# A change to a kernel

A Trainium2 kernel in raw Bass. Each change is traced through the code before it is run; then its result is given, and at the end why.

## The inputs

From the reference program:

~~~python
kernel_name = 'mk_conv_attn_hybrid_d2_conv_nchw256_r4_57004c'
~~~

The reference program's inputs, by name, type and shape:

~~~text
x: float32 [8, 64, 56, 56]
L0_conv_weight: float32 [64, 576]
L1_attn_Wq: float32 [64, 64]
L1_attn_bq: float32 [64]
L1_attn_Wk: float32 [64, 64]
L1_attn_bk: float32 [64]
L1_attn_Wv: float32 [64, 64]
L1_attn_bv: float32 [64]
L1_ffn_gate_w: float32 [64, 16]
L1_ffn_gate_b: float32 [16]
L1_ffn_w1: float32 [16, 64, 128]
L1_ffn_w2: float32 [16, 64, 128]
L1_ffn_w3: float32 [16, 128, 64]
~~~

## The kernel

This version passes the check below. Parts that the changes do not touch are left out, as marked.

~~~python
import concourse.bass as bass
from concourse import mybir
from contextlib import ExitStack
f32 = mybir.dt.float32
f32r = mybir.dt.float32r
i32 = mybir.dt.int32
u32 = mybir.dt.uint32
ALU = mybir.AluOpType
ACT = mybir.ActivationFunctionType
AX = mybir.AxisListType
BATCHES, CHANNELS, SIDE = 8, 64, 56
TOKENS = SIDE * SIDE
ROWS = 8
CHUNK = ROWS * SIDE
CHUNKS = TOKENS // CHUNK
ALL = BATCHES * CHUNKS
TILE = 112
PER = CHUNK // TILE
TILES = TOKENS // TILE
PAD = SIDE + 2
TAPS = 9
KERNEL = 3
EXPERTS, HIDDEN, TOP = 16, 128, 2
SLOTS = 128
SORTED_MOST = TOP * TOKENS // SLOTS + EXPERTS - 1
SLICE = -(-SORTED_MOST // CHUNKS)
PAIRS = SLICE // 2
SORTED_TILES = SLICE * CHUNKS
DIGIT = EXPERTS.bit_length() - 1
LAST_PAIRS = -(-(SORTED_MOST - SLICE * (CHUNKS - 1)) // 2)
ALL_PAIRS = PAIRS * (CHUNKS - 1) + LAST_PAIRS
FX_PARTS = ((0, 3), (3, PAIRS))
OCOLS = CHANNELS + 1
GN_EPS, LN_EPS = 1e-5, 1e-5
ONE = 1
ROWS_MOVED = 16 * TOP * PER
assert SLICE % 2 == 0 and TOKENS % CHUNK == 0 and 0 < LAST_PAIRS <= FX_PARTS[0][1]
LAG = {"pre": -CHUNKS, "post": 1, "experts": CHUNKS + 4}
SCATTERS = ((0,), (1, 2, 3), (4, 5, 6), (), (), (), ())
COMBINES = {5: (0, 1), 6: (2, 3), 7: (4, 5), 8: (6,)}
COMBINE_AT, COMBINED_AT = (11, 19, 22), (12, 21, 23)
LATE = ALL + 5
LAST = LATE + 2 * CHUNKS - 1
STEPS = [(2, "pre", "normed"),
         (4, "post", "attended"), (4, "post", "residual"), (4, "post", "norm2"), (4, "pre", "conv"), (4, "pre", "convolved"),
         (6, "held", "hold"), (7, "pre", "tokens"), (7, "post", "apply2"), (8, "post", "turned2"), (8, "pre", "norm1"),
         (10, "post", "gate"), (11, "post", "picked"), (12, "post", "gate_exp"), (12, "pre", "apply1"),
         (13, "post", "gates"), (14, "pre", "turned"), (21, "stats", "stats"),
         (22, "stats", "mean"), (23, "stats", "deviation"), (24, "stats", "variance"), (25, "stats", "scale")]
EXPERT_STEPS = sorted(
    (at + 5 * g, order, name, g) for g in range(PAIRS) for at, order, name in
    ((1, 1, "fx"), (3, 3, "hidden"), (3, 4, "gated"), (5, 0, "turn"), (7, 2, "down")))
NEXT_QUERIES = 0
KEYS = slice(1, CHANNELS)
MAX_FROM, MAX_TO = 2, 25
GROUP = 4
Z_AFTER = 2
PROBS = 6
SHIFT = 26
def wait_apart(engine, sem, value):
    engine.wait_ge(sem, value)
    engine.nop(nofuse=True)
def moved(count, parity):
    return (count + 1 - parity) // 2 * ROWS_MOVED
class Link:
    def __init__(self, engine, sem, start):
        self.engine, self.sem, self.start, self.count = engine, sem, start, 0
    def __call__(self, instruction, apart=False):
        instruction.then_inc(self.sem, 1)
        self.count += 1
        (wait_apart if apart else type(self.engine).wait_ge)(self.engine, self.sem, ONE + self.start + self.count)
class At:
    def __init__(self, u, c):
        self.u, self.c, self.static = u, c, isinstance(c, int)
        self.n = CHUNKS * u + c
        self.attends = 0 <= u < BATCHES
        self.ahead = self.attends and not (u == BATCHES - 1 and self.static and c == CHUNKS - 1)
        self.next_u = u + 1 if self.static and c == CHUNKS - 1 else u
        self.next_c = 0 if self.static and c == CHUNKS - 1 else c + 1
    def index(self, stage):
        return min(max(self.n - LAG[stage], 0), ALL)
    def active(self, stage):
        if stage == "held":
            return self.attends
        if stage == "stats":
            return 0 <= self.u + 2 < BATCHES
        return 0 <= self.n - LAG[stage] < ALL
    def scatters(self):
        return [CHUNKS * (self.u - 1) + c for c in SCATTERS[self.c]] if 0 <= self.u - 1 < BATCHES else []
    def combines(self):
        if self.n >= LATE:
            return [(2, ALL - 2 * CHUNKS + self.n - LATE)]
        image, place = (self.u - 3, self.c + CHUNKS) if self.c < 2 else (self.u - 2, self.c)
        chunks = COMBINES[place] if place in COMBINES and 0 <= image < BATCHES - 2 else ()
        return [(slot + 2 - len(chunks), CHUNKS * image + c) for slot, c in enumerate(chunks)]
    def stores(self):
        if self.attends:
            return [self] if self.active("experts") else []
        ends = self.n == ALL + LAG["experts"] - 1
        return [At(*divmod(n, CHUNKS)) for n in range(self.n - 1, self.n + ends) if ALL <= n < ALL + LAG["experts"]]
    def combined_before(self):
        return sum(len(At(*divmod(n, CHUNKS)).combines()) for n in range(self.n))
    def batch(self, stage):
        return (self.n - LAG[stage]) // CHUNKS
    def pair_count(self):
        return LAST_PAIRS if self.static and self.chunk("experts") == CHUNKS - 1 else PAIRS
    def pairs_before(self):
        index = self.index("experts")
        return index // CHUNKS * ALL_PAIRS + index % CHUNKS * PAIRS
    def chunk(self, stage):
        return self.index(stage) - CHUNKS * self.batch(stage)
def alone_pairs():
    bodies = [At(*divmod(n, CHUNKS)) for n in range(ALL, ALL + LAG["experts"])]
    return [(at, pair) for at in bodies for pair in range(at.pair_count())]
def expert_steps(at):
    if at.attends:
        return [(i, name, at, pair) for i, _, name, pair in EXPERT_STEPS
                if at.active("experts") and pair < at.pair_count()]
    steps, pairs = [], alone_pairs()
    here = [k for k, (mine, _) in enumerate(pairs) if mine.n == at.n]
    if here and here[-1] == len(pairs) - 1:
        here += [len(pairs) + k for k in range(3)]
    for place, k in enumerate(here):
        for name, behind in (("fx", 0), ("hidden", 1), ("gated", 1), ("down", 3), ("turn", 2)):
            if 0 <= k - behind < len(pairs):
                steps.append((1 + 4 * place, name) + pairs[k - behind])
    return steps
def iterations(engine, body):
    for n in range(-CHUNKS - 1, LAST + 1):
        body(At(*divmod(n, CHUNKS)))
def build(nc, x, conv_w, wq, bq, wk, bk, wv, bv, gate_w, gate_b, w1, w2, w3, out):
    def scratch(name, shape):
        return nc.dram_tensor(name, shape, f32, kind="Internal").ap()
    sorted_x = [scratch(f"sorted_x{p}", (2 * ALL_PAIRS * SLOTS, 2 * CHANNELS)) for p in range(2)]
    sorted_y = [scratch(f"sorted_y{p}", (2 * ALL_PAIRS * SLOTS, CHANNELS)) for p in range(2)]
    kept = scratch("kept", (ALL, TILE, PER * CHANNELS))
    x_v = x.rearrange("b c h w -> b c (h w)")
    out_v = out.rearrange("b c h w -> b c (h w)")
    ctx = ExitStack()
    with ctx:
        def sb(name, shape, dt=f32):
            return ctx.enter_context(nc.sbuf_tensor(name, shape, dt))
        def pb(name, shape, dt=f32):
            return ctx.enter_context(nc.psum_tensor(name, shape, dt))
        ident = sb("ident", [128, 128])
        pair_mean = sb("pair_mean", [128, 128])
        before = sb("before", [TILE, TILE])
        ones = sb("ones", [TILE, TILE])
        minus_half = sb("minus_half", [128, PER])
        expert_i = sb("expert_i", [TILE, EXPERTS], i32)
        expert_f = sb("expert_f", [TILE, EXPERTS])
        tile_i = sb("tile_i", [TILE, SORTED_TILES], i32)
        tile_f = sb("tile_f", [TILE, SORTED_TILES])
        not_first = sb("not_first", [TILE, EXPERTS * TILES])
        raw_w = sb("raw_w", [128, TAPS * CHANNELS])
        raw_a = sb("raw_a", [CHANNELS, 3, CHANNELS])
        wT = sb("wT", [128, 2, KERNEL, CHANNELS])
        wq_a = sb("wq_a", [CHANNELS, 2, CHANNELS])
        wk_a = sb("wk_a", [CHANNELS, 2, CHANNELS])
        wv_a = sb("wv_a", [CHANNELS, 2, CHANNELS])
        qk_hi = sb("qk_hi", [128, 128], f32r)
        qk_lo = sb("qk_lo", [128, 128], f32r)
        w_out = sb("w_out", [128, OCOLS])
        w12 = [sb(f"w12_{part}", [128, EXPERTS, 2 * HIDDEN], f32r) for part in ("hi", "lo")]
        w3s = sb("w3s", [HIDDEN, EXPERTS, CHANNELS])
        gate_s = sb("gate_s", [128, EXPERTS])
        gate_bb = sb("gate_bb", [TILE, EXPERTS])
        x_st = sb("x_st", [128, CHUNK])
        gn_stats = sb("gn_stats", [128, CHUNKS, 6])
        gn_mv = sb("gn_mv", [128, 2])
        gn_mean, gn_d, gn_q, gn_e, gn_var, gn_rstd, gn_bias = [
            sb(f"gn_{n}", [128, 1]) for n in ("mean", "d", "q", "e", "var", "rstd", "bias")]
        xh = sb("xh", [128, ROWS + 1, SIDE])
        x_now = sb("x_now", [128, CHUNK // 2])
        xg = sb("xg", [128, ROWS + 1, PAD])
        x_conv = sb("x_conv", [128, CHUNK // 2])
        tok = sb("tok", [TILE, TILES, CHANNELS])
        tok_held = sb("tok_held", [TILE, PER, CHANNELS])
        ln_s = sb("ln_s", [TILE, 4, PER])
        ln2_s = sb("ln2_s", [TILE, 4, PER])
        ln_c = sb("ln_c", [TILE, PER, CHANNELS])
        ln2_c = sb("ln2_c", [TILE, PER, CHANNELS])
        ln_q = sb("ln_q", [TILE, PER, CHANNELS])
        xn = sb("xn", [TILE, PER, 2, CHANNELS], f32r)
        k_a = [sb(f"k_a{p}", [128, TOKENS], f32r) for p in range(2)]
        v_s = [sb(f"v_s{p}", [TILE, TILES, CHANNELS]) for p in range(2)]
        q_a = sb("q_a", [128, 2, CHUNK], f32r)
        q_b = sb("q_b", [128, 2, CHUNK], f32r)
        prob = [sb(f"prob{i}", [TILE, CHUNK]) for i in range(PROBS)]
        max_part = sb("max_part", [TILE, PER, CHUNKS])
        max_neg = sb("max_neg", [TILE, PER])
        z_s = sb("z_s", [128, CHUNK])
        row_inv = sb("row_inv", [TILE, PER])
        t_now = sb("t_now", [TILE, PER, CHANNELS])
        xn2 = sb("xn2", [TILE, TILES, 2, CHANNELS], f32r)
        xn2T = sb("xn2T", [128, CHUNK])
        logit = sb("logit", [TILE, PER, EXPERTS])
        top8 = sb("top8", [TILE, PER, 8])
        top8_i = sb("top8_i", [TILE, PER, 8], u32)
        top_f = sb("top_f", [TILE, PER, TOP])
        pick1 = sb("pick1", [TILE, EXPERTS, TILES])
        pick2 = sb("pick2", [TILE, EXPERTS, TILES])
        gates = sb("gates", [TILE, 4, 2, TILES])
        gate_d = sb("gate_d", [TILE, PER])
        gate_e = sb("gate_e", [TILE, PER])
        picks = sb("picks", [TILE, EXPERTS, TILES])
        in_tile = sb("in_tile", [TILE, EXPERTS, TILES])
        upto = sb("upto", [TILE, EXPERTS, TILES])
        total_i = sb("total_i", [TILE, EXPERTS], i32)
        padded = sb("padded", [TILE, EXPERTS])
        run_end = sb("run_end", [TILE, EXPERTS])
        run_start = sb("run_start", [TILE, EXPERTS])
        tile_expert_f = sb("tile_expert_f", [TILE, SORTED_TILES])
        digit = sb("digit", [TILE, SLICE])
        digits = sb("digits", [TILE, CHUNKS, SLICE])
        code_f = sb("code_f", [TILE, CHUNKS, 2])
        codes = sb("codes", [TILE, 4, CHUNKS, 2], i32)
        slot_f = sb("slot_f", [TILE, TOP, TILES])
        slot = sb("slot", [TILE, 4, TOP, TILES], u32)
        fx = sb("fx", [SLOTS, SLICE, 2, CHANNELS])
        fxT = sb("fxT", [128, 2 * SLOTS], f32r)
        th = sb("th", [SLOTS, 2, HIDDEN])
        up = sb("up", [SLOTS, 2, HIDDEN])
        hid = sb("hid", [SLOTS, 2, HIDDEN])
        hidT = sb("hidT", [HIDDEN, 2 * SLOTS])
        fy = [sb(f"fy{p}", [SLOTS, SLICE, CHANNELS]) for p in range(2)]
        spare = (w3s[:].rearrange("p e c -> p (e c)"),
                 fx[:].rearrange("p t a c -> p (t a c)"))
        first_image = [at[:, half * CHUNK:(half + 1) * CHUNK] for at in spare for half in range(2)] + [z_s[:], xn2T[:], x_st[:]]
        got = [[sb(f"got{p}_{m}", [TILE, PER, CHANNELS]) for m in range(TOP)] for p in range(2)]
        tc = [sb(f"tc{p}", [TILE, PER, CHANNELS]) for p in range(2)]
        t_out = sb("t_out", [TILE, PER, 128])
        out_s = sb("out_s", [CHANNELS, CHUNK])
        ps_s = [pb(f"ps_s{i}", [128, 512]) for i in range(2)]
        ps_m = [pb(f"ps_m{i}", [128, 512]) for i in range(2)]
        ps_o = pb("ps_o", [128, 512])
        ps_x = pb("ps_x", [128, 512])
        ps_y = pb("ps_y", [128, 512])
        ps_z = pb("ps_z", [128, 512])
        started = ctx.enter_context(nc.semaphore("started"))
        names = """weights_in w12_in w_twice wt_done wt_ready aug_link aug_ready qk_prod_done qk_hi_ready qk_ready consts pool_chain
            w12_link w12_ready image_in w3_in x_st_in stats_done gn_link gn_mean_ready gn_mean_done gn_dev_ready gn_var_done
            gn_var_ready gn_rstd_ready gn_scale_ready xh_in xg_ready border_ready
            conv_done xconv_ready tt_done tok_ready ln_link ln_var ln_rstd xn_link xn_ready xt_done
            q_done q_ready k_ready
            qa_ready max_done max_red maxneg_ready shiftT_done shift_ready s_done p_ready pv_done
            z_ready outp_done o_link o_used t_out_dma
            ln2_link r_var r_rstd xn2_link r_xn_ready r_t_done r_t_ready logit_done r_link gates_link logit_used gate_d_ready gate_e_ready
            gate_ready picks_ready total_done total_ready rank_done rank_ready rt_link slots_ready experts_ready
            held zeroed scattered0 scattered1 fx_a_in fx_b_in fx_t_done fxT_ready h_done th_ready f_link hid_ready ht_done
            ht_ready y_done fy_ready fy_out0 fy_out1 gathered0 gathered1 tc_in0 tc_in1 c_link c_ready c_t_done out_ready
            stored""".split()
        s = {n: ctx.enter_context(nc.semaphore(n)) for n in names}
        block = ctx.enter_context(nc.Block())
        def cols(c):
            return bass.ds(c * CHUNK, CHUNK)
        def tiles(c):
            return bass.ds(c * PER, PER)
        def wide(ap, shape):
            return ap.to_broadcast(shape)
        def halo(at, half):
            return slice(1 if at.c == 0 and half == 0 else 0, ROWS if at.c == CHUNKS - 1 and half == 1 else ROWS + 1)
        def edges(n):
            return n // CHUNKS * 2 + (1 if n % CHUNKS < CHUNKS - 1 else 2)
        @block.sync
        def _(sp):
# ... lines 267 to 281 left out
            def load_halo(b, c, count):
                wait_apart(sp, s["xconv_ready"], ONE + count)
                for half in range(2):
                    rows = halo(At(b - 1, c), half)
                    first = c * ROWS - 1 + half + rows.start
                    sp.dma_start(xh[64 * half:64 * half + 64, rows, :].rearrange("p h w -> p (h w)"),
                                 x_v[b, :, bass.ds(first * SIDE, (rows.stop - rows.start) * SIDE)])\
                        .then_inc(s["xh_in"], 16)
                for half in range(2):
                    sp.dma_start(x_now[64 * half:64 * half + 64, :],
                                 x_v[b, :, bass.ds(c * CHUNK + half * (CHUNK // 2), CHUNK // 2)]).then_inc(s["xh_in"], 16)
            def load_slice(at, part):
                nxt = At(at.next_u, at.next_c) if at.static else None
                active, b, c, count = (at.active("experts"), at.batch("experts"), at.chunk("experts") + 1, PAIRS) \
                    if nxt is None else \
                    (nxt.active("experts"), nxt.batch("experts"), nxt.chunk("experts"), nxt.pair_count())
                first, last = FX_PARTS[part]
                if active and first < count:
                    if part == 0:
                        for parity in range(2):
                            wait_apart(sp, s[f"scattered{parity}"], moved((b + 1) * CHUNKS, parity))
                    if at.active("experts"):
                        wait_apart(sp, s["fx_t_done"], ONE + at.pairs_before() + min(last, at.pair_count()))
                    last = min(last, count)
                    sp.dma_start(fx[:, 2 * first:2 * last, :, :].rearrange("p t a c -> p t (a c)"),
                                 sorted_x[b % 2][bass.ds((c * SLICE + 2 * first) * SLOTS, 2 * (last - first) * SLOTS)]
                                 .rearrange("(t p) c -> p t c", p=SLOTS)).then_inc((s["fx_a_in"], s["fx_b_in"])[part], 16)
            def store_out(k):
                wait_apart(sp, s["out_ready"], ONE + k + 1)
                sp.dma_start(out_v[k // CHUNKS, :, cols(k % CHUNKS)], out_s[:]).then_inc(s["stored"], 16)
            def body(at, following=None):
                if at.active("stats") and at.u > -2:
                    n = at.n + 2 * CHUNKS
                    wait_apart(sp, s["stats_done"], ONE + n)
                    for half in range(2):
                        sp.dma_start(x_st[64 * half:64 * half + 64, :], x_v[at.u + 2, :, cols(at.c)])\
                            .then_inc(s["x_st_in"], 16)
                for _, k in at.combines():
                    if k >= 1:
                        wait_apart(sp, s["c_ready"], ONE + k - 1)
                    sp.dma_start(tc[k % 2][:].rearrange("p a c -> p (a c)"),
                                 kept[bass.ds(k, 1)].rearrange("a p c -> (a p) c")).then_inc(s[f"tc_in{k % 2}"], 16)
                if at.u == -2:
                    sp.wait_ge(s["stats_done"], ONE + CHUNKS)
                    sp.dma_start(w3s[:], w3.rearrange("e h c -> h e c")).then_inc(s["w3_in"], 16)
                    load_halo(0, 0, 0)
                if at.u == -1:
                    for pair in [at.c, at.c + 1] if at.static and at.c == CHUNKS - 1 else [at.c]:
                        wait_apart(sp, s["w12_ready"], ONE + pair)
                        for half in range(2):
                            for m, w in enumerate((w1, w2)):
                                sp.dma_start((th, up)[m][64 * half:64 * half + 64],
                                             w[bass.ds(pair * 2, 2)].rearrange("e c h -> c e h")).then_inc(s["w12_in"], 16)
                if at.active("post"):
                    r = at.index("post")
                    wait_apart(sp, s["o_used"], ONE + r + 1)
                    sp.dma_start(kept[bass.ds(r, 1)].rearrange("a p c -> (a p) c"),
                                 t_now[:].rearrange("p a c -> p (a c)")).then_inc(s["t_out_dma"], 16)
                if at.active("pre") and following is not None:
                    b, c = following
                    load_halo(b, c, at.index("pre") + 1)
                load_slice(at, 0)
                load_slice(at, 1)
                for _, k in at.combines():
                    store_out(k)
                for mine in at.stores():
                    e, b, many = mine.index("experts"), mine.batch("experts"), 2 * mine.pair_count()
                    wait_apart(sp, s["fy_ready"], ONE + mine.pairs_before() + mine.pair_count())
                    if b >= 2:
                        for parity in range(2):
                            wait_apart(sp, s[f"gathered{parity}"], moved((b - 1) * CHUNKS, parity))
                    sp.dma_start(sorted_y[b % 2][bass.ds(mine.chunk("experts") * (SLICE * SLOTS), many * SLOTS)]
                                 .rearrange("(t p) c -> p t c", p=SLOTS), fy[e % 2][:, 0:many, :]).then_inc(s[f"fy_out{e % 2}"], 16)
            for n in range(-CHUNKS - 1, LAST + 1):
                at, nxt = [At(*divmod(m, CHUNKS)) for m in (n, n + 1)]
                body(at, (nxt.u + 1, nxt.c) if n >= -CHUNKS and nxt.u + 1 < BATCHES else None)
            sp.wait_ge(s["stored"], ONE + 16 * ALL)
        @block.gpsimd
        def _(pool):
            g = nc.gpsimd
            for n in names:
                if n not in ("zeroed", "scattered0", "scattered1", "gathered0", "gathered1"):
                    g.sem_inc(s[n], 1)
            g.sem_inc(started, 1)
            pool.wait_ge(started, 1)
            chain = Link(pool, s["pool_chain"], 0)
            chain(g.memset(ident[:], 0.0))
            chain(g.affine_select(out=ident[:], in_=ident[:], compare_op=ALU.not_equal, fill=1.0, base=0,
                                  pattern=[[-1, 128]], channel_multiplier=1))
            chain(g.memset(pair_mean[:], 0.5))
            pm = pair_mean[:].rearrange("p (j k) -> p j k", k=2)
            chain(g.affine_select(out=pm, in_=pm, compare_op=ALU.is_ge, fill=0.0, base=0,
                                  pattern=[[-2, 64], [0, 2]], channel_multiplier=1))
            chain(g.affine_select(out=pm, in_=pm, compare_op=ALU.is_ge, fill=0.0, base=1,
                                  pattern=[[2, 64], [0, 2]], channel_multiplier=-1))
            chain(g.memset(ones[:], 1.0))
            chain(g.affine_select(out=before[:], in_=ones[:], compare_op=ALU.is_gt, fill=0.0, base=0,
                                  pattern=[[1, TILE]], channel_multiplier=-1))
            chain(g.memset(minus_half[:], -0.5))
            for first, last in FX_PARTS:
                for j in range(2 * (last - first)):
                    chain(g.memset(digit[:, 2 * first + j:2 * first + j + 1], float(EXPERTS ** j)))
            chain(g.iota(expert_i[:], pattern=[[1, EXPERTS]], base=0, channel_multiplier=0))
            chain(g.iota(tile_i[:], pattern=[[SLOTS, SORTED_TILES]], base=0, channel_multiplier=0))
            chain(g.tensor_copy(expert_f[:], expert_i[:]))
            chain(g.tensor_copy(tile_f[:], tile_i[:]))
            chain(g.memset(not_first[:], 1.0))
            chain(g.memset(not_first[:].rearrange("p (e t) -> p e t", t=TILES)[:, :, 0:1], 0.0))
            chain(g.memset(xg[:], 0.0))
            for p in range(2):
                chain(g.memset(v_s[p][:, :, 0:1], 1.0))
            chain(g.memset(xn[:, :, :, 0:1].bitcast(f32), 1.0))
            chain(g.memset(wq_a[:, 1, 0:1], 0.0))
            chain(g.memset(wk_a[:, 0, 0:1], 0.0))
            chain(g.memset(w_out[:], 0.0))
            for half in range(2):
                chain(g.memset(w_out[64 * half:64 * half + 1, CHANNELS:OCOLS], 1.0))
            chain(g.memset(t_out[:, :, CHANNELS:128], 0.0))
            chain(g.memset(fy[0][:], 0.0))
            g.memset(gn_q[:], 0.0).then_inc(s["consts"], 1)
            for p in range(2):
                for c in range(CHUNKS):
                    many = min(SLICE, 2 * ALL_PAIRS - c * SLICE)
                    for half in range(2):
                        g.dma_start(sorted_x[p][c * SLICE * SLOTS:(c * SLICE + many) * SLOTS, half * CHANNELS:(half + 1) * CHANNELS]
                                    .rearrange("(t p) c -> p t c", p=SLOTS), fy[0][:, 0:many, :])\
                            .then_inc(s["zeroed"], 16)
            pool.wait_ge(s["zeroed"], 4 * 16 * CHUNKS)
            def scatter(m):
                b, c = divmod(m, CHUNKS)
                wait_apart(pool, s["slots_ready"], ONE + b + 1)
                if m >= 2:
                    wait_apart(pool, s[f"scattered{m % 2}"], m // 2 * ROWS_MOVED)
                wait_apart(pool, s["r_xn_ready"], ONE + m + 1)
                if b >= 2:
                    wait_apart(pool, s["fx_a_in"], ONE + (b - 1) * CHUNKS * 16)
                    wait_apart(pool, s["fx_b_in"], ONE + (b - 1) * (CHUNKS - 1) * 16)
                for j in range(c * PER, (c + 1) * PER):
                    for k in range(TOP):
                        g.indirect_dma_start(
                            out=sorted_x[b % 2], out_offset=bass.IndirectOffsetOnAxis(ap=slot[:, b % 4, k, j:j + 1], axis=0),
                            in_=xn2[:, j, :, :].bitcast(f32).rearrange("p a c -> p (a c)"), in_offset=None).then_inc(s[f"scattered{m % 2}"], 16)
            def gather(k):
                b, c = divmod(k, CHUNKS)
                for parity in range(2):
                    wait_apart(pool, s[f"fy_out{parity}"], ONE + ((b + 1) * CHUNKS + 1 - parity) // 2 * 16)
                if k >= 1:
                    wait_apart(pool, s["c_ready"], ONE + k - 1)
                wait_apart(pool, s["slots_ready"], ONE + b + 1)
                for j in range(PER):
                    tile = c * PER + j
                    for m in range(TOP):
                        g.indirect_dma_start(
                            out=got[k % 2][m][:, j, :], out_offset=None, in_=sorted_y[b % 2],
                            in_offset=bass.IndirectOffsetOnAxis(ap=slot[:, b % 4, m, tile:tile + 1], axis=0)).then_inc(s[f"gathered{k % 2}"], 16)
            def norm1(at):
                wait_apart(pool, s["ln_var"], ONE + at.index("pre") + 1)
                g.tensor_tensor(ln_s[:, 3, :], ln_s[:, 2, :], minus_half[0:TILE, :], ALU.pow).then_inc(s["ln_rstd"], 1)
            def norm2(at):
                wait_apart(pool, s["r_var"], ONE + at.index("post") + 1)
                g.tensor_tensor(ln2_s[:, 3, :], ln2_s[:, 2, :], minus_half[0:TILE, :], ALU.pow).then_inc(s["r_rstd"], 1)
            def body(at):
                early = at.scatters() if at.c else []
                early = early[:1] if at.attends else early
                for m in early:
                    scatter(m)
                if at.active("post"):
                    norm2(at)
                if at.active("pre"):
                    norm1(at)
                for _, k in at.combines():
                    gather(k)
                for m in at.scatters()[len(early):]:
                    scatter(m)
                if at.active("stats") and at.static and at.c == CHUNKS - 1:
                    wait_apart(pool, s["gn_var_ready"], ONE + at.u + 3)
                    g.tensor_tensor(gn_rstd[:], gn_var[:], minus_half[:, 0:1], ALU.pow).then_inc(s["gn_rstd_ready"], 1)
            iterations(pool, body)
        @block.scalar
        def _(act):
            a = nc.scalar
            act.wait_ge(started, 1)
            def normed(at):
                n = at.index("pre")
                act.wait_ge(s["gn_scale_ready"], ONE + at.batch("pre") + 1)
                act.wait_ge(s["xh_in"], ONE + (n + 1) * 64)
                act.wait_ge(s["conv_done"], ONE + n)
                parts = [(slice(64 * half, 64 * half + 64), halo(at, half)) for half in range(2)] \
                    if at.c in (0, CHUNKS - 1) else [(slice(0, 128), slice(0, ROWS + 1))]
                for here, rows in parts:
                    last = a.activation(xg[here, rows, 1:1 + SIDE], xh[here, rows, :], ACT.Identity,
                                        bias=gn_bias[here, :], scale=gn_rstd[here, :])
                last.then_inc(s["xg_ready"], 1)
            def hold(at):
                wait_apart(act, s["o_used"], ONE + at.n)
                a.activation(tok_held[:], tok[:, tiles(at.c), :], ACT.Copy).then_inc(s["held"], 1)
            def tokens(at):
                n = at.index("pre")
                if at.attends:
                    act.wait_ge(s["held"], ONE + at.n + 1)
                wait_apart(act, s["tt_done"], ONE + n + 1)
                a.activation(tok[:, tiles(at.c), :].rearrange("p (h j) c -> p h j c", h=2),
                             ps_y[0:TILE, 0:PER * CHANNELS].rearrange("p (j h c) -> p h j c", j=2, h=2), ACT.Copy)\
                    .then_inc(s["tok_ready"], 1)
            def turned(at):
                n = at.index("pre")
                act.wait_ge(s["xt_done"], ONE + n + 1)
                a.activation(k_a[at.batch("pre") % 2][:, cols(at.c)], ps_y[:, 0:CHUNK], ACT.Copy).then_inc(s["k_ready"], 1)
            def turned2(at):
                r = at.index("post")
                act.wait_ge(s["r_t_done"], ONE + r + 1)
                act.wait_ge(s["logit_done"], ONE + r)
                a.activation(xn2T[:], ps_y[:, 0:CHUNK], ACT.Copy).then_inc(s["r_t_ready"], 1)
            def gate_exp(at):
                r = at.index("post")
                act.wait_ge(s["gate_d_ready"], ONE + r + 1)
                act.wait_ge(s["gate_ready"], ONE + r)
                a.activation(gate_e[:], gate_d[:], ACT.Exp).then_inc(s["gate_e_ready"], 1)
            def combined(k):
                act.wait_ge(s["c_t_done"], ONE + k + 1)
                act.wait_ge(s["stored"], ONE + k * 16)
                a.activation(out_s[:], ps_y[0:CHANNELS, 0:CHUNK], ACT.Copy).then_inc(s["out_ready"], 1)
            def expert(at, name, pair):
                f = at.pairs_before() + pair
                if name == "fx":
                    act.wait_ge(s["fx_t_done"], ONE + f + 1)
                    act.wait_ge(s["h_done"], ONE + f)
                    a.activation(fxT[:], ps_z[:, 0:2 * SLOTS], ACT.Copy).then_inc(s["fxT_ready"], 1)
                elif name == "hidden":
                    act.wait_ge(s["h_done"], ONE + f + 1)
                    act.wait_ge(s["hid_ready"], ONE + f)
                    a.activation(th[:], (ps_x if at.attends else ps_s[f % 2])[:].rearrange("p (t m h) -> p t m h", t=2, m=2)[:, :, 0, :],
                                 ACT.Tanh, scale=0.5).then_inc(s["th_ready"], 1)
                elif name == "turn":
                    act.wait_ge(s["ht_done"], ONE + f + 1)
                    act.wait_ge(s["y_done"], ONE + f)
                    a.activation(hidT[:], (ps_z if at.attends else ps_m[0])[:, 0:2 * SLOTS], ACT.Copy).then_inc(s["ht_ready"], 1)
                elif name == "down":
                    act.wait_ge(s["y_done"], ONE + f + 1)
                    if pair == 0:
                        act.wait_ge(s[f"fy_out{at.index('experts') % 2}"], ONE + at.index("experts") // 2 * 16)
                    a.activation(fy[at.index("experts") % 2][:, 2 * pair:2 * pair + 2, :],
                                 (ps_x if at.attends else ps_m[1])[:, 0:2 * CHANNELS].rearrange("p (t c) -> p t c", c=CHANNELS),
                                 ACT.Copy, scale=0.5).then_inc(s["fy_ready"], 1)
            events = {"normed": normed, "hold": hold, "tokens": tokens, "turned": turned,
                      "turned2": turned2, "gate_exp": gate_exp}
            def next_queries(n):
                act.wait_ge(s["q_done"], ONE + n + 1)
                a.activation(q_a[:, bass.ds(n % 2, 1), :].rearrange("p a c -> p (a c)"), ps_y[:, 0:CHUNK], ACT.Copy)\
                    .then_inc(s["qa_ready"], 1)
            def next_shift(n):
                wait_apart(act, s["shiftT_done"], ONE + n + 1)
                a.activation(q_a[0:1, bass.ds(n % 2, 1), :].rearrange("p a c -> p (a c)"), ps_y[0:1, 0:CHUNK], ACT.Copy)\
                    .then_inc(s["shift_ready"], 1)
            def body(at):
                experts = expert_steps(at)
                for i in range(TILES):
                    if at.attends:
                        act.wait_ge(s["s_done"], ONE + at.n * TILES + (i + 1))
                        a.activation(prob[(at.n * TILES + i) % PROBS][:], ps_s[i % 2][0:TILE, 0:CHUNK], ACT.Exp).then_inc(s["p_ready"], 1)
                    if i == Z_AFTER and at.active("post"):
                        act.wait_ge(s["pv_done"], ONE + at.index("post") * TILES + TILES)
                        act.wait_ge(s["outp_done"], ONE + at.index("post"))
                        a.activation(z_s[:], ps_o[:, 0:CHUNK], ACT.Copy).then_inc(s["z_ready"], 1)
                    for step, stage, name in STEPS:
                        if step == i and name in events and at.active(stage):
                            events[name](at)
                    for place, k in at.combines():
                        if i == COMBINED_AT[place]:
                            combined(k)
                    for step, name, mine, pair in experts:
                        if step == i:
                            expert(mine, name, pair)
                    if i == NEXT_QUERIES and at.ahead:
                        next_queries(at.n + 1)
                    if i == SHIFT and at.ahead:
                        next_shift(at.n + 1)
                if at.u == -1 and at.static and at.c == CHUNKS - 1:
                    next_queries(0)
                    next_shift(0)
            iterations(act, body)
        @block.vector
        def _(dve):
            v = nc.vector
            dve.wait_ge(started, 1)
            dve.wait_ge(s["weights_in"], ONE + 16 * 12)
            dve.wait_ge(s["consts"], ONE + 1)
            taps = raw_w[:, 0:TAPS * CHANNELS].rearrange("p (c k) -> p k c", k=TAPS)
            twice = tok[0:CHANNELS].rearrange("p t c -> p (t c)")[:, 0:6 * 128].rearrange("p (g k b c) -> p g k b c", g=2, k=KERNEL, b=2)
            minus = lambda m, many: raw_a[:, m, 0:1].to_broadcast([CHANNELS, many])
            for twin in range(2):
                v.tensor_tensor(wq_a[:, twin, KEYS], raw_a[:, 0, KEYS], minus(0, CHANNELS - 1), ALU.subtract)
                v.tensor_tensor(wk_a[:, twin, KEYS], raw_a[:, 1, KEYS], minus(1, CHANNELS - 1), ALU.subtract)
                last = v.tensor_tensor(wv_a[:, twin, KEYS], raw_a[:, 2, KEYS], minus(2, CHANNELS - 1), ALU.subtract)
            last.then_inc(s["aug_ready"], 1)
            for m in range(TAPS):
                row, at_col = m // KERNEL, m % KERNEL
                v.tensor_copy(twice[:, row // 2, at_col, 1 if row else 0, :], taps[0:CHANNELS, m, :])
            v.memset(twice[:, 1, :, 0, :], 0.0).then_inc(s["w_twice"], 1)
            dve.wait_ge(s["wt_done"], ONE + 1)
            v.tensor_copy(wT[:].rearrange("p g k c -> p (g k c)"), ps_x[:, 0:6 * CHANNELS]).then_inc(s["wt_ready"], 1)
            dve.wait_ge(s["qk_prod_done"], ONE + 1)
            v.tensor_copy(w_out[:, 0:CHANNELS], ps_y[:, 128:128 + CHANNELS])
            v.tensor_scalar(qk_hi[:], ps_y[:, 0:128], 0.125, None, ALU.mult).then_inc(s["qk_hi_ready"], 1)
            dve.wait_ge(s["qk_hi_ready"], ONE + 1)
            v.scalar_tensor_tensor(out=qk_lo[:], in0=ps_y[:, 0:128], scalar=0.125, in1=qk_hi[:].bitcast(f32),
                                   op0=ALU.mult, op1=ALU.subtract).then_inc(s["qk_ready"], 1)
            def expert_weights(pair):
                dve.wait_ge(s["w12_in"], ONE + (pair + 1) * 4 * 16)
                for m, raw in enumerate((th, up)):
                    hi, lo = [part[:, bass.ds(pair * 2, 2), m * HIDDEN:(m + 1) * HIDDEN] for part in w12]
                    v.tensor_copy(hi, raw[:]).then_inc(s["w12_link"], 1)
                    dve.wait_ge(s["w12_link"], ONE + pair * 2 + m + 1)
                    last = v.tensor_tensor(lo, raw[:], hi.bitcast(f32), ALU.subtract)
                last.then_inc(s["w12_ready"], 1)
                dve.wait_ge(s["w12_ready"], ONE + pair + 1)
            def layer_norm(link, source, var_sem, ln_c, ln_s):
                link(v.tensor_reduce(ln_s[:, 0, :], source, AX.X, ALU.add))
                link(v.tensor_scalar(ln_s[:, 1, :], ln_s[:, 0, :], 1.0 / CHANNELS, None, ALU.mult))
                link(v.tensor_tensor(ln_c[:], source, ln_s[:, 1, :].unsqueeze(2).to_broadcast([TILE, PER, CHANNELS]),
                                     ALU.subtract))
                link(v.tensor_tensor(ln_q[:], ln_c[:], ln_c[:], ALU.mult))
                link(v.tensor_reduce(ln_s[:, 1, :], ln_q[:], AX.X, ALU.add))
                v.tensor_scalar(ln_s[:, 2, :], ln_s[:, 1, :], 1.0 / CHANNELS, LN_EPS, ALU.mult, ALU.add)\
                    .then_inc(s[var_sem], 1)
            def stats(at):
                n = at.n + 2 * CHUNKS
                if at.u == -2:
                    dve.wait_ge(s["image_in"], ONE + CHUNKS * 32)
                    for c in range(CHUNKS):
                        v.bn_stats(gn_stats[:, c, :], first_image[c]).then_inc(s["stats_done"], 1)
# ... lines 613 to 615 left out
                if not (at.static and at.c == CHUNKS - 1):
                    return
                b = at.u + 2
                wait_apart(dve, s["stats_done"], ONE + (b + 1) * CHUNKS)
                v.bn_aggr(gn_mv[:], gn_stats[:].rearrange("p a b -> p (a b)")).then_inc(s["gn_mean_ready"], 1)
            def last_of_image(event):
                return lambda at: event(at.u + 2) if at.static and at.c == CHUNKS - 1 else None
            def deviation(b):
                link = Link(dve, s["gn_link"], b * 4)
                dve.wait_ge(s["gn_mean_done"], ONE + b + 1)
                link(v.tensor_copy(gn_mean[:], ps_y[:, 0:1]))
                link(v.tensor_tensor(gn_d[:], gn_mv[:, 0:1], gn_mean[:], ALU.subtract))
                link(v.tensor_tensor(gn_q[:], gn_d[:], gn_d[:], ALU.mult))
                v.tensor_tensor(gn_e[:], gn_mv[:, 1:2], gn_q[:], ALU.add).then_inc(s["gn_dev_ready"], 1)
            def scale(b):
                link = Link(dve, s["gn_link"], b * 4 + 3)
                dve.wait_ge(s["gn_var_done"], ONE + b + 1)
                v.tensor_scalar(gn_var[:], ps_y[:, 1:2], GN_EPS, None, ALU.add).then_inc(s["gn_var_ready"], 1)
                dve.wait_ge(s["gn_rstd_ready"], ONE + b + 1)
                link(v.tensor_tensor(gn_q[:], gn_mean[:], gn_rstd[:], ALU.mult))
                v.tensor_scalar(gn_bias[:], gn_q[:], -1.0, None, ALU.mult).then_inc(s["gn_scale_ready"], 1)
            def border(at):
                n = at.index("pre")
                if at.c in (0, CHUNKS - 1):
                    dve.wait_ge(s["conv_done"], ONE + n)
                    edge = xg[0:64, 0:1, :] if at.c == 0 else xg[64:128, ROWS:ROWS + 1, :]
                    v.memset(edge, 0.0).then_inc(s["border_ready"], 1)
            def conv(at):
                n = at.index("pre")
                dve.wait_ge(s["conv_done"], ONE + n + 1)
                dve.wait_ge(s["tt_done"], ONE + n)
                v.tensor_tensor(x_conv[:], ps_z[:, 0:CHUNK // 2], x_now[:], ALU.add)\
                    .then_inc(s["xconv_ready"], 1)
            def norm1(at):
                n = at.index("pre")
                dve.wait_ge(s["tok_ready"], ONE + n + 1)
                layer_norm(Link(dve, s["ln_link"], n * 5), tok[:, tiles(at.c), :], "ln_var", ln_c, ln_s)
# ... lines 653 to 663 left out
            def next_queries(n):
                dve.wait_ge(s["qa_ready"], ONE + n + 1)
                here = bass.ds(n % 2, 1)
                flat = lambda ap: ap.rearrange("p a c -> p (a c)")
                v.tensor_tensor(flat(q_b[:, here, :]), ps_y[:, 0:CHUNK], flat(q_a[:, here, :]).bitcast(f32), ALU.subtract)\
                    .then_inc(s["q_ready"], 1)
            def reduces(n, which):
                for m in which:
                    dve.wait_ge(s["max_done"], ONE + n * TILES + (m + 1))
                    v.tensor_reduce(max_part[:, m % PER, m // PER:m // PER + 1],
                                    ps_m[m % 2][0:TILE, 0:CHUNK], AX.X, ALU.max).then_inc(s["max_red"], 1)
            def max_total(n):
                dve.wait_ge(s["max_red"], ONE + (n + 1) * TILES)
                dve.wait_ge(s["shiftT_done"], ONE + n)
                v.tensor_reduce(max_neg[:], max_part[:], AX.X, ALU.max, negate=True).then_inc(s["maxneg_ready"], 1)
# ... lines 679 to 692 left out
            def norm2(at):
                r = at.index("post")
                dve.wait_ge(s["o_used"], ONE + r + 1)
                layer_norm(Link(dve, s["ln2_link"], r * 5), t_now[:], "r_var", ln2_c, ln2_s)
# ... lines 697 to 728 left out
            def gates_of(at):
                r, b, here = at.index("post"), at.batch("post"), tiles(at.chunk("post"))
                link = Link(dve, s["gates_link"], r * 2)
                dve.wait_ge(s["gate_e_ready"], ONE + r + 1)
                link(v.tensor_scalar(gate_d[:], gate_e[:], 1.0, None, ALU.add))
                link(v.reciprocal(gates[:, b % 4, 0, here], gate_d[:]))
                v.tensor_tensor(gates[:, b % 4, 1, here], gate_e[:], gates[:, b % 4, 0, here], ALU.mult)\
                    .then_inc(s["gate_ready"], 1)
            flat3 = lambda t: t[:].rearrange("p e t -> p (e t)")
            def route_pick(b):
                dve.wait_ge(s["gate_ready"], ONE + (b + 1) * CHUNKS)
                v.tensor_tensor(picks[:], pick1[:], pick2[:], ALU.add).then_inc(s["picks_ready"], 1)
            def route_total(b, link):
                dve.wait_ge(s["total_done"], ONE + b + 1)
                v.tensor_copy(flat3(in_tile), ps_y[0:TILE, 0:EXPERTS * TILES]).then_inc(s["total_ready"], 1)
                dve.wait_ge(s["total_ready"], ONE + b + 1)
            def route_rank(b, link):
                link(v.tensor_tensor_scan(flat3(upto), not_first[:], flat3(in_tile), 0.0, ALU.mult, ALU.add))
                link(v.tensor_scalar(total_i[:], upto[:, :, TILES - 1], float(SLOTS - 1), None, ALU.add))
                link(v.tensor_tensor(upto[:], upto[:], in_tile[:], ALU.subtract))
                dve.wait_ge(s["rank_done"], ONE + b + 1)
                v.tensor_tensor(flat3(upto), flat3(upto), ps_y[0:TILE, 0:EXPERTS * TILES], ALU.add).then_inc(s["rank_ready"], 1)
                dve.wait_ge(s["rank_ready"], ONE + b + 1)
            def route_runs(b, link):
                shift = SLOTS.bit_length() - 1
                link(v.tensor_scalar(total_i[:], total_i[:], shift, shift, ALU.arith_shift_right, ALU.arith_shift_left))
                link(v.tensor_copy(padded[:], total_i[:]))
                link(v.tensor_tensor_scan(run_end[:], ones[:, 0:EXPERTS], padded[:], 0.0, ALU.mult, ALU.add))
                link(v.tensor_tensor(run_start[:], run_end[:], padded[:], ALU.subtract))
            def route_start(b, link):
                link(v.tensor_tensor(upto[:], upto[:], run_start[:].unsqueeze(2).to_broadcast([TILE, EXPERTS, TILES]), ALU.add))
            def route_slot(b, link, m):
                link(v.tensor_tensor(picks[:], (pick1, pick2)[m][:], upto[:], ALU.mult))
                link(v.tensor_reduce(slot_f[:, m, :], picks[:].rearrange("p e t -> p t e"), AX.X, ALU.add))
            def route_slots(b, link):
                v.tensor_copy(slot[:, b % 4, :, :], slot_f[:]).then_inc(s["slots_ready"], 1)
                dve.wait_ge(s["slots_ready"], ONE + b + 1)
# ... lines 766 to 780 left out
            ROUTE = {15: route_total, 16: route_rank, 17: route_runs, 18: route_start, 19: lambda b, l: route_slot(b, l, 0),
# ... lines 782 to 784 left out
            def expert(at, name, pair):
                f = at.pairs_before() + pair
                if name == "gated":
                    dve.wait_ge(s["th_ready"], ONE + f + 1)
                    both = (ps_x if at.attends else ps_s[f % 2])[:].rearrange("p (t m h) -> p t m h", t=2, m=2)
                    v.scalar_tensor_tensor(out=up[:], in0=th[:], scalar=1.0, in1=both[:, :, 0, :],
                                           op0=ALU.add, op1=ALU.mult).then_inc(s["f_link"], 1)
                    dve.wait_ge(s["f_link"], ONE + f + 1)
                    dve.wait_ge(s["ht_done"], ONE + f)
                    v.tensor_tensor(hid[:], up[:], both[:, :, 1, :], ALU.mult).then_inc(s["hid_ready"], 1)
            def combine(k):
                b, c = divmod(k, CHUNKS)
                dve.wait_ge(s[f"gathered{k % 2}"], (k // 2 + 1) * ROWS_MOVED)
                dve.wait_ge(s[f"tc_in{k % 2}"], ONE + (k // 2 + 1) * 16)
# ... lines 799 to 811 left out
            def body(at):
# ... lines 813 to 817 left out
                for i in range(TILES):
# ... lines 819 to 822 left out
                    for step, stage, name in STEPS:
                        if step == i and name in events and at.active(stage):
                            events[name](at)
                    for place, k in at.combines():
                        if i == COMBINE_AT[place]:
                            combine(k)
# ... lines 829 to 849 left out
        def _(pe):
# ... lines 851 to 880 left out
            def shift(n):
                pe.wait_ge(s["maxneg_ready"], ONE + n + 1)
                for j in range(PER):
                    last = t.transpose(ps_y[:, j * TILE:(j + 1) * TILE],
                                       max_neg[:, j:j + 1].to_broadcast([TILE, 128]), ident[0:TILE, 0:TILE])
                last.then_inc(s["shiftT_done"], 1)
# ... lines 887 to 898 left out
            def weigh(n, u, first):
                if first == 0:
                    pe.wait_ge(s["z_ready"], ONE + n)
                for i in range(first, first + GROUP):
                    pe.wait_ge(s["p_ready"], ONE + n * TILES + (i + 1))
                    side = 64 * (i % 2)
                    t.matmul(ps_o[side:side + CHANNELS, 0:CHUNK], v_s[u % 2][:, i, :], prob[(n * TILES + i) % PROBS][:],
                             start=(i < 2), stop=(i >= TILES - 2)).then_inc(s["pv_done"], 1)
            class Bank:
                def __init__(self):
                    self.readers = []
                def take(self, *readers):
                    for name, count in self.readers:
                        wait_apart(pe, s[name], ONE + count)
                    self.readers = list(readers)
# ... lines 914 to 928 left out
            def tokens(at):
                n = at.index("pre")
                bank_y.take(("tok_ready", n + 1))
                wait_apart(pe, s["xconv_ready"], ONE + n + 1)
                for j in range(2):
                    last = t.transpose(ps_y[0:TILE, j * 128:(j + 1) * 128], x_conv[:, j * TILE:(j + 1) * TILE], ident[:])
                last.then_inc(s["tt_done"], 1)
            def turned(at):
                n = at.index("pre")
                bank_y.take(("k_ready", n + 1))
                pe.wait_ge(s["xn_ready"], ONE + n + 1)
                for j in range(PER):
                    last = t.transpose(ps_y[:, j * TILE:(j + 1) * TILE],
                                       xn[:, j, :, :].bitcast(f32).rearrange("p a b -> p (a b)"),
                                       ident[0:TILE, 0:TILE])
                last.then_inc(s["xt_done"], 1)
            def queries(n, u, c):
                bank_y.take(("q_ready", n + 1))
                pe.wait_ge(s["k_ready"], ONE + n + 1)
                t.matmul(ps_y[:, 0:CHUNK], qk_hi[:], k_a[u % 2][:, cols(c)], start=True, stop=False)
                t.matmul(ps_y[:, 0:CHUNK], qk_lo[:], k_a[u % 2][:, cols(c)], start=False, stop=True).then_inc(s["q_done"], 1)
            def attended(at):
                r = at.index("post")
                bank_y.take(("o_used", r + 1))
                pe.wait_ge(s["z_ready"], ONE + r + 1)
                for j in range(PER):
                    last = t.matmul(ps_y[0:TILE, j * OCOLS:(j + 1) * OCOLS], z_s[:, j * TILE:(j + 1) * TILE], w_out[:],
                                    start=True, stop=True)
                last.then_inc(s["outp_done"], 1)
            def turned2(at):
                r = at.index("post")
                bank_y.take(("r_t_ready", r + 1))
                wait_apart(pe, s["r_xn_ready"], ONE + r + 1)
                for j in range(PER):
                    last = t.transpose(ps_y[:, j * TILE:(j + 1) * TILE], xn2[:, at.chunk("post") * PER + j, :, :].bitcast(f32).rearrange("p a c -> p (a c)"), ident[0:TILE, 0:TILE])
                last.then_inc(s["r_t_done"], 1)
            def gate(at):
                r = at.index("post")
                bank_y.take(("logit_used", r + 1))
                for j in range(PER):
                    last = t.matmul(ps_y[0:TILE, j * EXPERTS:(j + 1) * EXPERTS], xn2T[:, j * TILE:(j + 1) * TILE],
                                    gate_s[:], start=True, stop=True)
                last.then_inc(s["logit_done"], 1)
            def combined(k):
                bank_y.take(("out_ready", k + 1))
                wait_apart(pe, s["c_ready"], ONE + k + 1)
                for j in range(PER):
                    last = t.transpose(ps_y[:, j * TILE:(j + 1) * TILE], t_out[:, j, :], ident[0:TILE, 0:TILE])
                last.then_inc(s["c_t_done"], 1)
            def mean(at):
                if at.static and at.c == CHUNKS - 1:
                    b = at.u + 2
                    bank_y.take(("gn_var_ready", b + 1))
                    pe.wait_ge(s["gn_mean_ready"], ONE + b + 1)
                    t.matmul(ps_y[:, 0:1], pair_mean[:], gn_mv[:, 0:1], start=True, stop=True).then_inc(s["gn_mean_done"], 1)
            def variance(at):
                if at.static and at.c == CHUNKS - 1:
                    b = at.u + 2
                    pe.wait_ge(s["gn_dev_ready"], ONE + b + 1)
                    t.matmul(ps_y[:, 1:2], pair_mean[:], gn_e[:], start=True, stop=True).then_inc(s["gn_var_done"], 1)
            flat_picks = picks[:].rearrange("p e t -> p (e t)")
            def route_total(b):
                bank_y.take(("total_ready", b + 1))
                pe.wait_ge(s["picks_ready"], ONE + b + 1)
                t.matmul(ps_y[0:TILE, 0:EXPERTS * TILES], ones[:], flat_picks, start=True, stop=True).then_inc(s["total_done"], 1)
            def route_rank(b):
                bank_y.take(("rank_ready", b + 1))
                t.matmul(ps_y[0:TILE, 0:EXPERTS * TILES], before[:], flat_picks, start=True, stop=True).then_inc(s["rank_done"], 1)
# ... lines 997 to 1046 left out
            def body(at):
                pre, post = (at.index(n) for n in ("pre", "post"))
                if at.n <= ALL:
                    bank_x.readers = [("fy_ready", at.pairs_before())]
                    bank_z.readers = [("ht_ready", at.pairs_before()), ("xconv_ready", pre)]
                if at.n == ALL:
                    for bank in bank_h:
                        bank.readers = [("p_ready", ALL * TILES)]
                    for bank in (bank_turn, bank_down):
                        bank.readers = [("max_red", ALL * TILES)]
                bank_y.readers = [] if at.attends and at.c else \
                    [("k_ready", pre), ("logit_used", post), ("out_ready", at.combined_before()),
# ... lines 1059 to 1063 left out
                for i in range(TILES):
# ... lines 1065 to 1079 left out
                    for step, stage, name in STEPS:
                        if step == i and name in events and at.active(stage):
                            events[name](at)
                    for place, k in at.combines():
                        if i == COMBINED_AT[place]:
                            combined(k)
# ... lines 1086 to 1101 left out
def max_reach(i):
    return min(TILES, max(0, -(-(i - MAX_FROM + 1) * TILES // (MAX_TO - MAX_FROM))))
INPUTS = ["x", "L0_conv_weight", "L1_attn_Wq", "L1_attn_bq", "L1_attn_Wk", "L1_attn_bk", "L1_attn_Wv", "L1_attn_bv",
          "L1_ffn_gate_w", "L1_ffn_gate_b", "L1_ffn_w1", "L1_ffn_w2", "L1_ffn_w3"]
def kernel(**inputs):
# ... lines 1107 to 1111 left out
    for name in INPUTS:
        a = np.ascontiguousarray(inputs[name])
        arrays[f"in_{name}"] = a
        args.append(nc.dram_tensor(f"in_{name}", a.shape, mybir.dt.from_np(a.dtype), kind="ExternalInput").ap())
    args.append(nc.dram_tensor("out_x", (BATCHES, CHANNELS, SIDE, SIDE), f32, kind="ExternalOutput").ap())
    build(nc, *args)
    return run_bass_kernel_spmd(nc, [arrays], core_ids=[0]).results[0]["out_x"]
~~~

## The check

Each version is built for the chip and then run in the instruction-level simulator with its race detector on. The run must end, and the outputs must be finite and agree with the reference within bounds. A version can fail by a data race, a semaphore race, a deadlock, NaN or inf, wrong values, a read of memory that it has not written, or a refusal by the build. The simulator fills memory that was never written with NaN and refuses most reads of bytes that still belong to an earlier tile.

## Change 1, to the kernel above

~~~diff
--- before.py
+++ after.py
@@ -449,7 +449,7 @@
                     norm2(at)
                 if at.active("pre"):
                     norm1(at)
-                for _, k in at.combines():
+                for _, k in At(*divmod(at.n + 1, CHUNKS)).combines():
                     gather(k)
                 for m in at.scatters()[len(early):]:
                     scatter(m)
~~~

### Trace

1. Single hunk, in the Pool `body`: the gather loop iterates `At(*divmod(at.n + 1, CHUNKS)).combines()` instead of `at.combines()`. Each body n issues the gathers that belonged to body n+1. Touched: `got[k % 2]`, `sorted_y[b % 2]`, `slot`, `gathered0/1`, and the waits on `fy_out0/1`, `c_ready`, `slots_ready`. The combine, tc-load and store loops on other engines keep `at.combines()`.

2. Constants: CHUNKS = 7, BATCHES = 8, ALL = 56, LATE = ALL + 5 = 61, LAST = 61 + 14 - 1 = 74. `iterations` runs n = -8..74. On the first trip, n = -8, `At(-1, 0)` gives image -4, so chunks is `()`. Nothing is issued.

3. Middle trip: can an early gather wait on a store that itself needs later Pool work? For image b, expert index 7b+6 runs at n = 7b+6+11 = 7(b+2)+3, and the Sync queue stores it at the end of that body. The first gathers (place 5) now sit in body 7(b+2)+4, after `norm2(at)` and `norm1(at)` of that body. The store's `fy_ready` comes from body c=3, whose Pool work precedes. No cycle there.

4. Place 6 gathers, chunks 2 and 3, now sit in body c=5. `wait_apart(pool, s["c_ready"], ONE + k - 1)` asks for combines 0 and 1, placed by `COMBINE_AT` at i = 11 and 19 of body c=5. Those combines wait on `gathered` counts issued in body c=4. They do not need Pool work behind the waiting gather.

5. Body c=6: gathers 4 and 5 wait for combines 2 and 3 at i = 11 and 19 of the same body. Behind them stands the `gn_rstd` op, which the vector engine wants in `scale` at i = 25, with `mean` at 22. Since 19 comes before 22, Pool is released in time. Body c=0 of the next image: gather 6 waits for combine 4 at i = 11, then `scatter` follows; its `slots_ready` comes from routing at i = 15 and later. That order holds too.

6. Is `got` overwritten while being read? Gather k waits until c_ready counts k-1 combines, so combine k-2, the previous user of `got[k % 2]`, has signalled. The same wait stops two same-parity gathers from mixing in `gathered{k%2}`. The combine's tail is left out, but this relation is the same in counts at any issue position. `sorted_y[b % 2]` reuse is held by the Sync waits on `gathered` with `moved((b - 1) * CHUNKS, parity)`, now met sooner. `slot[:, b % 4]` keeps four images.

7. Late part, first trip: body n=60 issues gather 42 (k = 56 - 14 + 61 - 61). It needs image 6's stores through index 48, which runs at n=59. `stores()` at n=60 returns `At(59)`, a Sync action needing expert steps that spill into body 60; scatters are over by n=58. Gather 49 lands in body 67, while index 55 is stored at n=66 through `ends`. Both are reachable.

8. Late part, last trip: body n=74 evaluates `At(75).combines()`. The branch `if self.n >= LATE: return [(2, ALL - 2 * CHUNKS + self.n - LATE)]` has no upper bound: k = 42 + 75 - 61 = 56. Body 73 already issued k = 55, the last real chunk. So `gather(56)` is an extra call, with b, c = 8, 0.

9. Its first wait, parity 0: `ONE + ((b + 1) * CHUNKS + 1 - parity) // 2 * 16` = 1 + (63 + 1)//2 * 16 = 1 + 32*16 = 513. The increments on `fy_out0` are one `sem_inc` of 1, plus 16 per store of even index e. Indices 0..55 hold 28 even ones: 1 + 448 = 449. No store comes for e ≥ 56, since `active("experts")` is false and `stores()` filters n < ALL + 11 = 67. So 449 never reaches 513.

10. Can something else release it? The `slots_ready` wait further on, ONE + 9, would also lack a source after eight images, as `route_slots` adds one per image. The indices `slot[:, 0, ...]` and `sorted_y[0]` are legal, so nothing obliges a refusal at build. The Sync queue may finish with all 56 stores, but the Pool queue is still parked inside the block, so the run cannot end.

11. Weighing: the steady-state shift looks covered by its waits, and no race or stale read appears in the printed lines. The final trip is certain on any schedule: Pool waits for `fy_out0` ≥ 513 when at most 449 can arrive. The forecast is a hang at the end of the kernel.

Verdict before the run: it deadlocks (chance of passing: 3 in 100).

### Result

The version deadlocked.

~~~text
DeadlockException: Deadlock detected!
simulate(): machine quiescent with 5 timeline(s) still parked — deadlock:
  Core 0: PL is stuck at I-6240 (EventSemaphore, just after kernel.py:434): fy_out0 (Sem195) is 449 and must be >= 513. Everything found on this core that adds to it has run; SP I-1975 (DMACopy, kernel.py:353) is the last in program order.
  Core 0: SP is stuck at I-55412 (EventSemaphore, just after kernel.py:311): barrier_Pool_Activation_PE_DVE_SP_release (Sem97) is 0 and must be >= 1. PL I-55415 (EventSemaphore) would add 4, but comes 23 instructions after I-6240, where PL is stuck.
  Core 0: PE is stuck at I-55408 (EventSemaphore, just after kernel.py:976): barrier_Pool_Activation_PE_DVE_SP_release (Sem97) is 0 and must be >= 1. PL I-55415 (EventSemaphore) would add 4, but comes 23 instructions after I-6240, where PL is stuck.
  Core 0: DVE is stuck at I-55410 (EventSemaphore, just after kernel.py:807): barrier_Pool_Activation_PE_DVE_SP_release (Sem97) is 0 and must be >= 1. PL I-55415 (EventSemaphore) would add 4, but comes 23 instructions after I-6240, where PL is stuck.
  Core 0: ACT is stuck at I-55406 (EventSemaphore, just after kernel.py:503): barrier_Pool_Activation_PE_DVE_SP_release (Sem97) is 0 and must be >= 1. PL I-55415 (EventSemaphore) would add 4, but comes 23 instructions after I-6240, where PL is stuck.
~~~

## Trying a fix

Steps 8 and 9 found this: the message's `fy_out0` at 449 against 513 is Pool's parity-0 wait in `gather(56)`; the other four engines only await Pool's barrier. The repair must end the shifted loop at chunk 55, keeping every earlier gather one body ahead.

~~~diff
--- before.py
+++ after.py
@@ -450,5 +450,5 @@
                 if at.active("pre"):
                     norm1(at)
-                for _, k in At(*divmod(at.n + 1, CHUNKS)).combines():
+                for _, k in At(*divmod(at.n + 1, CHUNKS)).combines() if at.n < LAST else []:
                     gather(k)
                 for m in at.scatters()[len(early):]:
~~~

With `at.n < LAST`, body 74 issues no gather, and body 73 still issues chunk 55, so all 56 combines keep their data and Pool reaches the closing barrier. No semaphore count or buffer changes. The failing run had already reached that barrier on the other four engines, so a further deadlock is unlikely; the remaining risk is a wrong value or race reported only after completion, which the unchanged `c_ready` and `fy_out` waits make small. Chance of passing: 94 in 100.

The patched version passed the check.

The pass confirms that guarding body 74 ends the hang and that no second fault showed under the check; the patched version was not run on a chip. The patch cures the fault: the call that could never be served is gone, every real gather stays one body early, and no order is added or given up. `combines()` itself still has no upper bound, but no printed loop now evaluates it past `LAST`.

## Why change 1 failed

The deciding rule comes from the code and the message: a wait above the total of all increments is never met. A chip would hang on it too, since no instruction supplies the missing 64; not run there. In the original kernel the loop read `at.combines()` with n at most 74, so k stopped at 55 and each wait on a store had its source.

The trace in hindsight. Steps 8 and 9 decided it, and their arithmetic recounts. The message confirms step 10's guess that Sync finishes its stores: SP is parked at the closing barrier. The other missing source in step 10 also recounts: `slots_ready` would need 10 and gets 1 + 8 = 9, with one `route_slots` for each of the eight images; the lines that call it are left out. The patched version does not have it, as it too belonged to `gather(56)`. Its pass supports steps 3 to 7 in the simulator: moving the other gathers one body earlier is tolerated. Step 6 rested partly on the left-out tail of `combine`, as it said.

To carry over. When a loop body is changed to use the next iteration's work list, evaluate that list at last + 1 and check for an upper bound. Then compare the extra item's wait value with the total of all increments.
